# Graph network: two edge convolutions, an MLP and scan-based attention

A Trainium2 kernel in raw Bass, and a series of changes to it. Each change is traced through the code, then its result is given.

The kernel runs two graph convolutions, a per-edge MLP whose three passes are interleaved with them, and an attention stage built from running maxima and sums over edges. Each engine has its own program, in which `each` walks the groups of 512 edges, or the MLP's chunks of 1024, with a Python prologue, a `Fori` loop unrolled by four, and an epilogue. The sync engine loads and stores rows, gpsimd gathers and scatters, the tensor engine transposes and multiplies into eight PSUM banks, and the scalar and vector engines do the rest. Rotating buffers are indexed by `g.parity` or `g.slot(SLOTS)`. Order between instructions comes from named semaphore counts awaited through `wait`, `wait_fill`, `end_of` and direct `wait_ge` calls.

## The inputs

The reference program's inputs, by name, type and shape:

~~~text
x: float32 [50000, 64]
src: int32 [25000]
dst: int32 [25000]
edge_attr_2: float32 [25000, 2]
edge_attr_3: float32 [25000, 3]
L0_gnn_W1: float32 [25, 64, 64]
L0_gnn_root1: float32 [64, 64]
L0_gnn_bias1: float32 [64]
L0_gnn_W2: float32 [25, 64, 64]
L0_gnn_root2: float32 [64, 64]
L0_gnn_bias2: float32 [64]
L1_gnn_Wd1: float32 [3, 64]
L1_gnn_bd1: float32 [64]
L1_gnn_g1: float32 [64]
L1_gnn_b1: float32 [64]
L1_gnn_Wd2: float32 [64, 64]
L1_gnn_bd2: float32 [64]
L1_gnn_g2: float32 [64]
L1_gnn_b2: float32 [64]
L1_gnn_W1: float32 [64, 64]
L1_gnn_W2: float32 [64, 64]
L1_gnn_W3: float32 [64, 64]
~~~

## The kernel

This version passes the check below. Parts that the changes do not touch are left out, as marked.

~~~python
from contextlib import ExitStack
import concourse.bass as bass
from concourse import mybir
F32 = mybir.dt.float32
BF16 = mybir.dt.bfloat16
I32 = mybir.dt.int32
ALU = mybir.AluOpType
ACT = mybir.ActivationFunctionType
AX = mybir.AxisListType.X
P = 128
C = 64
K = 5
TPG = 4
EG = TPG * P
NPP = 8
NG = P * NPP
KC = 3
KO = K * C
KR = 2 * K - 1
ARENA = 15200
U = 68
ROW = 3 * U
SLOTS = 4
RESTART = -(2.0 ** 127)
SKIP = 1000000.0
EPS = 1e-5
UNROLL = 4
class Group:
    def __init__(self, h, off):
        self.h, self.off = h, off
    def __add__(self, d):
        return Group(self.h, self.off + d)
    def __sub__(self, d):
        return Group(self.h, self.off - d)
    @property
    def parity(self):
        return self.off % 2
    def times(self, per, plus=0):
        if self.h is None:
            return per * self.off + plus
        return self.h * (UNROLL * per) + (per * self.off + plus)
    def slot(self, slots):
        return self.off % slots
# ... lines 44 to 49 left out
    def within(self, n, first=0):
        return self.h is not None or first <= self.off < n
class Steps:
    def __init__(self, sem, names):
        self.sem, self.names = sem, names.split()
# ... lines 55 to 59 left out
def wait(eng, steps, g, name=None):
    value = steps.at(g, name)
    if not isinstance(value, int) or value > 0:
        eng.wait_ge(steps.sem, value)
def wait_fill(eng, sems, g, per):
    value = g.uses(per, len(sems))
    if not isinstance(value, int) or value > 0:
        eng.wait_ge(sems[g.slot(len(sems))], value)
def build(nc, a, out):
    E = a["src"].shape[0]
    N = a["x"].shape[0]
    EGROUPS = -(-E // EG)
    NGROUPS = -(-N // NG)
    assert EGROUPS == NGROUPS and EGROUPS % 2 == 1
    G = EGROUPS
    TILES = G * TPG
    MT = 2 * TPG
    MG = -(-TILES // MT)
    LAYER2 = ((0, MG - 6), (MG - 6, MG))
    TAILP = (N - (NGROUPS - 1) * NG) // NPP
# ... lines 80 to 82 left out
    REST = E % P
    with ExitStack() as ctx:
        def sb(name, shape, dt=F32):
            return ctx.enter_context(nc.sbuf_tensor(name, shape, dt))
        def sem(name):
            return ctx.enter_context(nc.semaphore(name))
        def pair(name):
            return [sem(name + "_even"), sem(name + "_odd")]
        def steps(name, names):
            return Steps(sem(name), names)
        def signals(prefix, names):
            return {n: steps(f"{prefix}_{n}", n) for n in names.split()}
        T1 = nc.dram_tensor("T1", (3 * N, U), F32, kind="Internal").ap()
        M2 = nc.dram_tensor("M2", (TILES * P + 1, C), F32, kind="Internal").ap()
        MT2 = nc.dram_tensor("MT2", (C, TILES * P), F32, kind="Internal").ap()
        B2 = nc.dram_tensor("B2", (TILES * P, 2 * C), F32, kind="Internal").ap()
        begins_d = nc.dram_tensor("begins_d", (TILES * P + 2,), BF16, kind="Internal").ap()
        ends_d = nc.dram_tensor("ends_d", (TILES * P,), BF16, kind="Internal").ap()
# ... lines 101 to 127 left out
        DT = sb("DT", [P, MG * MT // 2, P])
# ... lines 129 to 132 left out
            def __init__(self, start=0):
                self.at = start
# ... lines 135 to 179 left out
        V = conv_mem.take([P, TPG, K * C])
        ZT = [conv_mem.take([P, K, P]) for _ in (0, 1)]
        Z = [conv_mem.take([P, TPG // 2, K * P]) for _ in (0, 1)]
# ... lines 183 to 199 left out
        XT = [att_mem.take([P, EG]) for _ in (0, 1)]
# ... lines 201 to 212 left out
        PREP = 10
        COLS = len(turns)
        ROW_LOADS = 16 * 19
        MLP_WEIGHTS = 16 * (2 + 1 + 2 * len(mcol))
        WEIGHTS = 16 * (2 * (K + 4) + 6)
        bank = [ctx.enter_context(nc.psum_tensor(f"bank{i}", [P, 512], F32)) for i in range(8)]
# ... lines 219 to 235 left out
        block = ctx.enter_context(nc.Block())
        def each(eng, step, before, after, n=G, ahead=2, first=0):
            middle = first + 3
            rounds = max(0, (n - ahead - middle) // UNROLL)
            for g in range(first - before, middle):
                step(Group(None, g))
            if rounds:
                with eng.Fori(0, rounds) as h:
                    for g in range(middle, middle + UNROLL):
                        step(Group(h, g))
            for g in range(middle + UNROLL * rounds, n + after):
                step(Group(None, g))
# ... lines 248 to 256 left out
        s_mvar, s_mroot = sem("mlp_variances"), sem("mlp_roots")
        def end_of(eng, steps_, n=G):
            eng.wait_ge(steps_.sem, n * len(steps_.names))
        def conv_sems(n):
            s = {
# ... lines 262 to 272 left out
            else:
                s.update(signals("c2", "h idx et ets er"))
                s["gathered"] = [sem(f"c2_gathered_{i}") for i in range(SLOTS)]
                s["gidx"] = steps("c2_gidx", "src dst")
                s["base"] = steps("c2_base", "acc out")
                s["mstore"], s["tstore"], s["bstore"] = pair("c2_mstore"), pair("c2_tstore"), pair("c2_bstore")
            return s
        cs = {1: conv_sems(1), 2: conv_sems(2)}
        at = {
            "gathered": [sem(f"a_gathered_{i}") for i in range(SLOTS)], "scattered": [sem(f"a_scattered_{i}") for i in range(SLOTS)],
            "x1": steps("a_x1", "src dst"), "rstd": steps("a_rstd", "ln exp"),
            "bload": pair("a_bload"), "rload": pair("a_rload"), "cut": [sem(f"a_cut_{i}") for i in range(SLOTS)],
            "q": steps("a_q", "q1 q2"),
            "s1": steps("a_s1", "carry max rise"), "exp": steps("a_exp", "fall p gain d0"),
            "s2": steps("a_s2", "pv scan"), "rec": steps("a_rec", "ln exp"), "fin": steps("a_fin", "y out"),
            **signals("a", "gidx sidx xt xr ce sq var xts rt full ft run"),
        }
        def scatter_done(eng, s):
            for slot in range(SLOTS):
                eng.wait_ge(s["scattered"][slot], 16 * TPG * ((G + SLOTS - 1 - slot) // SLOTS))
        def stores_done(eng, sems, per=16):
            for par in (0, 1):
                eng.wait_ge(sems[par], per * ((G + 1 - par) // 2))
        @block.sync
        def _(sp):
            sp.wait_ge(s_mem, 3)
            for q, name in ((0, "src"), (1, "dst")):
                v = a[name]
                sp.dma_start(rows_i[:, q, 0:P], v[0:P * P].rearrange("(t p) -> t p", p=P)).then_inc(s_rows, 16)
                sp.dma_start(rows_i[0:FULL1, q, P:2 * P],
                             v[P * P:P * P + FULL1 * P].rearrange("(t p) -> t p", p=P)).then_inc(s_rows, 16)
                sp.dma_start(rows_i[FULL1:FULL1 + 1, q, P:P + REST],
                             v[E - REST:E].rearrange("(t p) -> t p", t=1)).then_inc(s_rows, 16)
            dst = a["dst"]
            sp.dma_start(rows_i[0:1, 2, 1:P], dst[0:P - 1].rearrange("(t p) -> t p", t=1)).then_inc(s_rows, 16)
            sp.dma_start(rows_i[1:P, 2, 0:P], dst[P - 1:P * P - 1].rearrange("(t p) -> t p", p=P)).then_inc(s_rows, 16)
            sp.dma_start(rows_i[0:FULL1, 2, P:2 * P],
                         dst[P * P - 1:P * P - 1 + FULL1 * P].rearrange("(t p) -> t p", p=P)).then_inc(s_rows, 16)
            sp.dma_start(rows_i[FULL1:FULL1 + 1, 2, P:P + REST],
                         dst[E - REST - 1:E - 1].rearrange("(t p) -> t p", t=1)).then_inc(s_rows, 16)
            sp.dma_start(rows_i[:, 3, 0:P], dst[1:P * P + 1].rearrange("(t p) -> t p", p=P)).then_inc(s_rows, 16)
            sp.dma_start(rows_i[0:FULL1, 3, P:2 * P],
                         dst[P * P + 1:P * P + 1 + FULL1 * P].rearrange("(t p) -> t p", p=P)).then_inc(s_rows, 16)
            sp.dma_start(rows_i[FULL1:FULL1 + 1, 3, P:P + REST - 1],
                         dst[E - REST + 1:E].rearrange("(t p) -> t p", t=1)).then_inc(s_rows, 16)
            sp.wait_ge(s_prep, PREP)
            for k, d in ((0, begins_d), (1, ends_d)):
                sp.dma_start(d[0:P * P].rearrange("(t p) -> t p", p=P), rows_r[:, k, 0:P]).then_inc(s_rst, 16)
                sp.dma_start(d[P * P:TILES * P].rearrange("(t p) -> t p", p=P),
                             rows_r[0:ROWS1, k, P:2 * P]).then_inc(s_rst, 16)
            sp.dma_start(begins_d[TILES * P:TILES * P + 2].rearrange("(t p) -> t p", t=1), pad16[0:1, :]).then_inc(s_rst, 16)
            sp.dma_start(M2[0:1, :], zero[0:1, 0:C]).then_inc(s_m0, 16)
            def node_rows(view, g):
                if g.h is None and g.off == NGROUPS - 1:
                    return view[(NGROUPS - 1) * NG:N].rearrange("(p j) c -> p j c", j=NPP), TAILP
                return view[bass.ds(g.times(NG), NG)].rearrange("(p j) c -> p j c", j=NPP), P
            def load_ends(s, n):
                wait(sp, s["agg"], n - 2)
                sp.sem_inc(sp_gate, 1)
                sp.dma_start(ends_cut[n.parity][:, :],
                             ends_d[bass.ds(n.from_end(G, EG), EG)].rearrange("(a e) -> a e", a=1).broadcast_to([C, EG]))\
                    .then_inc(s["cut"][n.parity], 16)
            sp.wait_ge(s_rst, 80)
            sp.wait_ge(s_col, COLS)
            sp.wait_ge(s_mem, 9)
            s = cs[1]
            def step1(g):
# ... lines 340 to 364 left out
            def step2(g):
# ... lines 366 to 385 left out
                if (g - 1).within(G):
                    n = g - 1
                    wait(sp, t["agg"], n)
                    sp.sem_inc(sp_gate, 1)
                    sp.dma_start(MT2[:, bass.ds(n.from_end(G, EG), EG)], agg[n.parity]).then_inc(t["tstore"][n.parity], 16)
                if (g + 1).within(G):
                    load_ends(t, g + 1)
                if g.within(G):
                    wait(sp, t["base"], g, "out")
                    sp.sem_inc(sp_gate, 1)
                    sp.dma_start(B2[bass.ds(g.from_end(G, EG), EG)].rearrange("(t p) c -> p t c", p=P),
                                 be[g.parity]).then_inc(t["bstore"][g.parity], 16)
            each(sp, step2, 1, 2)
            for name in ("mstore", "tstore", "bstore"):
                stores_done(sp, t[name])
            def step3(g):
                if (g + 2).within(G):
                    n = g + 2
                    wait(sp, at["run"], n - 2)
                    sp.sem_inc(sp_gate, 1)
                    sp.dma_start(runs[n.parity][:, :], MT2[:, bass.ds(n.times(EG), EG)]).then_inc(at["rload"][n.parity], 16)
                    wait(sp, at["s1"], n - SLOTS, "max")
                    sp.sem_inc(sp_gate, 1)
                    sp.dma_start(begins_cut[n.slot(SLOTS)][:, :],
                                 begins_d[bass.ds(n.times(EG), EG + 2)].rearrange("(a e) -> a e", a=1).broadcast_to([P, EG + 2]))\
                        .then_inc(at["cut"][n.slot(SLOTS)], 16)
                if (g + 1).within(G):
                    n = g + 1
                    wait(sp, at["x1"], n - 2, "dst")
                    sp.sem_inc(sp_gate, 1)
                    sp.dma_start(b2[n.parity], B2[bass.ds(n.times(EG), EG)].rearrange("(t p) c -> p t c", p=P))\
                        .then_inc(at["bload"][n.parity], 16)
            each(sp, step3, 2, 0, ahead=2)
        @block.gpsimd
        def _(pool):
# ... lines 421 to 424 left out
            pool.iota(rowI[:, :], pattern=[[P, TILES]], base=1, channel_multiplier=1).then_inc(s_iota, 1)
            pool.wait_ge(s_mem, 7)
            pool.wait_ge(s_rows, ROW_LOADS)
            for i in (0, 1):
                W = a[f"L0_gnn_W{i + 1}"]
# ... lines 430 to 452 left out
            def scatter(g, s, table, bound, width):
                for j in range(TPG):
                    pool.indirect_dma_start(
                        out=table,
                        out_offset=bass.IndirectOffsetOnAxis(sidx[g.slot(SLOTS)][:, j:j + 1], 0),
                        in_=srow[g.slot(SLOTS)][:, j, 0:width], in_offset=None, bounds_check=bound, oob_is_err=False,
                    ).then_inc(s["scattered"][g.slot(SLOTS)], 16)
            s = cs[1]
            def step(g):
                if (g + 3).within(G):
                    n = g + 3
                    wait(pool, s["gidx"], n)
                    wait(pool, s["ecen"], n - 2)
                    pool.sem_inc(pool_gate, 1)
                    gather(n.parity, a["x"], 0, C, s["gathered"])
                if (g - 1).within(G):
                    n = g - 1
                    if n.h is None and n.off == 0:
                        pool.wait_ge(s_zero, 16)
                    wait(pool, s["sidx"], n)
                    wait(pool, s["rowid"], n)
                    wait(pool, s["row"], n)
                    pool.sem_inc(pool_gate, 1)
                    scatter(n, s, T1, third_bound, U)
# ... lines 477 to 481 left out
            def step(g):
                n = g + 3
                if n.within(G):
                    wait(pool, t["gidx"], n, "dst")
                    wait(pool, t["base"], n - SLOTS, "acc")
                    wait(pool, t["idx"], n - SLOTS)
                    pool.sem_inc(pool_gate, 1)
                    gather(n.slot(SLOTS), T1n, 0, ROW, t["gathered"])
                    gather(n.slot(SLOTS), T1n, 1, ROW, t["gathered"])
# ... lines 491 to 494 left out
            def step(g):
                if (g + 3).within(G):
                    n = g + 3
                    wait(pool, at["gidx"], n)
                    wait(pool, at["x1"], n - SLOTS, "src")
                    pool.sem_inc(pool_gate, 1)
                    gather(n.slot(SLOTS), M2, 0, C, at["gathered"])
                if (g - 1).within(G):
                    n = g - 1
                    wait(pool, at["sidx"], n)
                    wait(pool, at["fin"], n, "out")
                    pool.sem_inc(pool_gate, 1)
                    scatter(n, at, out, out_bound, C)
# ... lines 508 to 510 left out
        def _(act):
            act.wait_ge(s_mem, 5)
            for buf, name in ((ea3, "edge_attr_3"), (ea2, "edge_attr_2")):
                v = a[name]
                act.dma_start(buf[:, 0], v[0:P * P, :].rearrange("(t p) c -> t (p c)", p=P)).then_inc(s_rows, 16)
                act.dma_start(buf[0:FULL1, 1], v[P * P:P * P + FULL1 * P, :].rearrange("(t p) c -> t (p c)", p=P))\
                    .then_inc(s_rows, 16)
                act.dma_start(buf[FULL1:FULL1 + 1, 1, 0:REST * v.shape[1]],
                              v[E - REST:E, :].rearrange("(t p) c -> t (p c)", t=1)).then_inc(s_rows, 16)
            act.wait_ge(s_mem, 7)
            for j in range(MT):
                act.dma_start(Wd1[4 * j:4 * j + 3, j, :], a["L1_gnn_Wd1"]).then_inc(s_w1, 16)
# ... lines 523 to 550 left out
            ZP = 80
# ... lines 552 to 557 left out
            def step(g):
                if (g + 2).within(MG):
                    e = g + 2
                    wait(act, m1["turn"], e - 2)
                    act.activation(e3s[e.parity][:, :].rearrange("p (t c) -> p t c", c=4),
                                   E3x[:, bass.ds(e.times(MT), MT), :], ACT.Copy).then_inc(m1["copy"].sem, 1)
                if (g + 1).within(MG):
                    e = g + 1
                    wait(act, m1["turn"], e)
                    wait(act, m1["product"], e - 2)
                    act.activation(e3T[e.parity], bank[e.parity][0:4 * MT, 0:P], ACT.Copy)\
                        .then_inc(m1["turned"].sem, 1)
                if g.h is None and g.off == 0:
                    hat_weights()
                if (g - 1).within(MG):
                    e = g - 1
                    wait(act, m1["keep"], e)
                    wait(act, m1["var"], e - 2)
                    act.activation(mq[e.parity][:, :, :], mc[:, bass.ds(e.times(MT), MT), :], ACT.Square)\
                        .then_inc(m1["square"].sem, 1)
# ... lines 578 to 580 left out
            def layer2(first, last):
                def step(g):
                    if (g + 1).within(last, first):
                        e = g + 1
                        wait(act, m2["turn"], e)
                        wait(act, m2["product"], e - 2)
                        act.activation(mg[e.parity], bank[e.parity][:, :], ACT.Gelu, scale=mcol["g1"][:, :],
                                       bias=mcol["b1"][:, :]).then_inc(m2["gelu"].sem, 1)
                    if g.within(last, first):
                        wait(act, m2["keep"], g)
                        wait(act, m2["var"], g - 2)
                        act.activation(mq[g.parity][:, :, :], mc[:, bass.ds(g.times(MT), MT), :], ACT.Square)\
                            .then_inc(m2["square"].sem, 1)
                each(act, step, 1, 0, last, first=first)
            layer2(*LAYER2[0])
            def conv(n):
                s = cs[n]
                def step(g):
# ... lines 599 to 607 left out
                    if n == 1 and (g - 1).within(G):
                        e = g - 1
                        wait_fill(act, s["scattered"], e - SLOTS, 16 * TPG)
                        act.activation(sidx[e.slot(SLOTS)][:, :], back_tiles_of(thirdI, e), ACT.Copy)\
                            .then_inc(s["sidx"].sem, 1)
                        act.activation(srow[e.slot(SLOTS)][:, :, C], back_tiles_of(rowI, e), ACT.Copy)\
                            .then_inc(s["rowid"].sem, 1)
# ... lines 615 to 667 left out
            def copy_gidx(g):
                wait_fill(act, at["gathered"], g - SLOTS, 16 * TPG)
                act.activation(gidx[g.slot(SLOTS)][:, 0:TPG], tiles_of(idxI, g), ACT.Copy).then_inc(at["gidx"].sem, 1)
            for i in range(SLOTS):
                wait_fill(act, cs[2]["gathered"], Group(None, G - SLOTS + i), 32 * TPG)
            end_of(act, cs[2]["idx"])
            for g in range(SLOTS):
                copy_gidx(Group(None, g))
            act.wait_ge(s_mvar, 2)
            act.activation(mst[:, 2, :], mst[:, 1, :], ACT.Sqrt).then_inc(s_mroot, 1)
            def step(g):
                wait(act, m3["turn"], g)
                act.activation(DT[:, bass.ds(g.times(MT // 2), MT // 2), :],
                               bank[g.parity][:, :].rearrange("p (t e) -> p t e", e=P), ACT.Gelu,
                               scale=mcol["g2"][:, :], bias=mcol["b2"][:, :]).then_inc(m3["gelu"].sem, 1)
            each(act, step, 0, 0, MG)
            act.preload_act_table_set("natural_log_exp_and_others")
            end_of(act, m3["gelu"], MG)
            def step(g):
                if (g + 2).within(G):
                    e = g + 2
                    wait_fill(act, at["rload"], e, 16)
                    wait(act, at["full"], e - 1)
                    act.activation(bank[1][0:C, :], runs[e.parity][:, :], ACT.Copy).then_inc(at["run"].sem, 1)
                if (g - 1).within(G):
                    e = g - 1
                    wait_fill(act, at["scattered"], e - SLOTS, 16 * TPG)
                    act.activation(sidx[e.slot(SLOTS)][:, :], tiles_of(outI, e), ACT.Copy).then_inc(at["sidx"].sem, 1)
                if (g - 1).within(G):
                    e = g - 1
                    wait(act, at["rt"], e)
                    wait(act, at["fin"], e - 2, "out")
                    act.activation(rec[e.parity][:, :, :], output[:, :, 0, :], ACT.Ln).then_inc(at["rec"].sem, 1)
                    wait(act, at["rec"], e, "ln")
                    act.activation(rec[e.parity][:, :, :], rec[e.parity][:, :, :], ACT.Exp, scale=-1.0)\
                        .then_inc(at["rec"].sem, 1)
                if (g + 1).within(G):
                    e = g + 1
                    wait(act, at["xt"], e)
                    wait(act, at["ce"], e - 1)
                    act.activation(XR[:, :], bank[0][:, :], ACT.Copy).then_inc(at["xr"].sem, 1)
                if (g + 3).within(G, SLOTS):
                    copy_gidx(g + 3)
                if g.within(G):
                    rise = decay = bank[2 + g.parity]
                    wait(act, at["s1"], g, "rise")
                    wait(act, at["s2"], g - 1, "scan")
                    act.activation(pp[:, :], rise[:, :], ACT.Relu, scale=-1.0).then_inc(at["exp"].sem, 1)
                    wait(act, at["exp"], g, "fall")
                    act.activation(pp[:, :], pp[:, :], ACT.Exp, scale=-1.0).then_inc(at["exp"].sem, 1)
                    act.activation(decay[:, :], rise[:, :], ACT.Relu).then_inc(at["exp"].sem, 1)
                    wait(act, at["exp"], g, "gain")
                    act.activation(decay[:, :], decay[:, :], ACT.Exp, scale=-1.0).then_inc(at["exp"].sem, 1)
                if (g + 1).within(G):
                    e = g + 1
                    wait(act, at["ce"], e)
                    wait(act, at["var"], e - 1)
                    act.activation(squares, bank[0][:, :], ACT.Square).then_inc(at["sq"].sem, 1)
                if (g + 1).within(G):
                    e = g + 1
                    wait(act, at["var"], e)
                    wait(act, at["xts"], e - 1)
                    act.activation(rstd[:, :], bank[7][:, :], ACT.Ln, bias=eps_col[:, :]).then_inc(at["rstd"].sem, 1)
                    wait(act, at["rstd"], e, "ln")
                    act.activation(rstd[:, :], rstd[:, :], ACT.Exp, scale=-0.5).then_inc(at["rstd"].sem, 1)
            each(act, step, 3, 1, ahead=3)
        @block.tensor
        def _(pe):
# ... lines 736 to 743 left out
            def step(g):
                if (g + 1).within(MG):
                    e = g + 1
                    wait(pe, m1["copy"], e)
                    wait(pe, m1["turned"], e - 2)
                    pe.sem_inc(pe_gate, 1)
                    pe.transpose(bank[e.parity][0:4 * MT, 0:P], e3s[e.parity][:, :], ident[:, :])\
                        .then_inc(m1["turn"].sem, 1)
                if g.within(MG):
                    wait(pe, m1["turned"], g)
                    wait(pe, m1["keep"], g - 2)
                    pe.sem_inc(pe_gate, 1)
                    pe.matmul(bank[2 + g.parity][:, :], e3T[g.parity], Wd1[:, :, :].rearrange("k t c -> k (t c)"),
                              start=True, stop=True).then_inc(m1["product"].sem, 1)
            each(pe, step, 1, 0, MG)
            def turn_chunk(g, s, mx):
                wait(pe, s["norm"], g)
                wait(pe, s["gelu"], g - 2)
                for q in range(MT // 2):
                    tr = pe.transpose(bank[g.parity][:, q * P:q * P + P], mx[g.parity][:, q * P:q * P + P],
                                      ident[:, :])
                tr.then_inc(s["turn"].sem, 1)
            def layer2(first, last):
                def step(g):
                    if (g + 1).within(last, first):
                        turn_chunk(g + 1, m2, mx)
                    if g.within(last, first):
                        wait(pe, m2["gelu"], g)
                        wait(pe, m2["keep"], g - 2)
                        for q in range(MT // 2):
                            mm = pe.matmul(bank[2 + g.parity][:, q * P:q * P + P], mg[g.parity][:, q * P:q * P + P],
                                           Wd2[:, :, :].rearrange("k t c -> k (t c)"), start=True, stop=True)
                        mm.then_inc(m2["product"].sem, 1)
# ... lines 777 to 779 left out
            def conv(n):
                s = cs[n]
                def turn_z(g, j):
# ... lines 783 to 788 left out
                    for c in range(chunks):
                        tr = pe.transpose(bank[j % 2][:, c * P:c * P + P],
                                          Z[g.parity][:, j // 2, (first + c) * P:(first + c + 1) * P], ident[:, :])
                    tr.then_inc(s["turn"].sem, 1)
                def product_pair(g, q):
                    def part(r, chunk, weights, rows, start, stop):
# ... lines 795 to 807 left out
                def turn_messages(e):
# ... lines 809 to 811 left out
                    for j in range(TPG):
                        tr = pe.transpose(bank[4][0:C, j * P:j * P + P], msg[:, j, :], ident[:, :])
                    tr.then_inc(s["mt"].sem, 1)
                def turn_nodes(g):
                    wait(pe, s["xn"], g)
# ... lines 817 to 821 left out
                    for q in range(4):
                        tr = pe.transpose(bank[6][:, q * P:q * P + P],
                                          nh[:, 2 * q:2 * q + 2, :].rearrange("p t c -> p (t c)"), ident[:, :])
                    tr.then_inc(s["npe"].sem, 1)
                def node_roots(g):
                    wait(pe, s["nts"], g)
# ... lines 828 to 835 left out
                def turn_ends(g):
# ... lines 837 to 839 left out
                    for j in range(TPG):
                        tr = pe.transpose(bank[6][:, j * P:j * P + P],
                                          (lnc, lnq)[g.parity][:, 2 * j:2 * j + 2, :].rearrange("p t c -> p (t c)"), ident[:, :])
                    tr.then_inc(s["et"].sem, 1)
                def end_roots(g):
                    wait(pe, s["ets"], g)
# ... lines 846 to 850 left out
                def turn_back(e):
# ... lines 852 to 854 left out
                    for j in range(TPG):
                        tr = pe.transpose(bank[5][:, j * C:j * C + C], agg[e.parity][:, j * P:j * P + P],
                                          ident[0:C, 0:C])
                    tr.then_inc(s["at"].sem, 1)
                def step(g):
                    if g.within(G):
                        product_pair(g, 0)
                        if n == 2:
                            turn_ends(g)
                        turn_z(g, 2)
                    if (g - 1).within(G):
                        turn_messages(g - 1)
                    if g.within(G):
                        turn_z(g, 3)
                        if n == 2:
                            end_roots(g)
                        turn_nodes(g)
                    if (g + 1).within(G):
                        turn_z(g + 1, 0)
                    if g.within(G):
                        product_pair(g, 1)
                    if (g + 1).within(G):
                        turn_z(g + 1, 1)
                    if g.within(G):
                        node_roots(g)
                    if (g - 1).within(G):
                        turn_back(g - 1)
# ... lines 882 to 896 left out
            def step(g):
                if g.within(G):
                    wait(pe, at["xts"], g)
                    for b, W in ((2, Wqk), (4, Wv)):
                        pe.matmul(bank[b + g.parity][:, :], W[:, :, :].rearrange("p t c -> p (t c)"),
                                  XT[g.parity][:, :], start=False, stop=True, skip_group_check=True)\
                            .then_inc(at["q"].sem, 1)
                if (g + 1).within(G):
                    e = g + 1
                    wait(pe, at["x1"], e, "dst")
                    wait(pe, at["xts"], e - 1)
                    pe.sem_inc(pe_gate, 1)
                    rows = x1[e.slot(SLOTS)].rearrange("p (t e) c -> p t (e c)", e=2)
                    for j in range(TPG):
                        tr = pe.transpose(bank[0][:, j * P:j * P + P], rows[:, j], ident[:, :])
                    tr.then_inc(at["xt"].sem, 1)
                    offsets(e, 2, "s2", "scan")
                    wait(pe, at["xr"], e)
                    pe.matmul(bank[0][:, :], centre[:, :], XR[:, :], start=True, stop=True).then_inc(at["ce"].sem, 1)
                    offsets(e, 4, "s2", "pv")
                    wait(pe, at["sq"], e)
                    wait(pe, at["rstd"], e - 1, "ln")
                    pe.sem_inc(pe_gate, 1)
                    pe.matmul(bank[7][:, :], means[:, :], squares, start=True, stop=True).then_inc(at["var"].sem, 1)
                if (g + 2).within(G):
                    e = g + 2
                    wait(pe, at["full"], e)
                    wait(pe, at["x1"], e - 1, "dst")
                    wait(pe, at["rstd"], e - 1, "ln")
                    pe.sem_inc(pe_gate, 1)
                    for j in range(TPG):
                        tr = pe.transpose(bank[7][:, j * C:j * C + C], full[e.parity][:, j * P:j * P + P],
                                          ident[0:C, 0:C])
                    tr.then_inc(at["ft"].sem, 1)
                if g.within(G):
                    wait(pe, at["s2"], g, "scan")
                    wait(pe, at["fin"], g - 1, "y")
                    pe.sem_inc(pe_gate, 1)
                    for j in range(TPG):
                        tr = pe.transpose(bank[6][:, j * P:j * P + P], sums[g.parity][:, j * P:j * P + P],
                                          ident[:, :])
                    tr.then_inc(at["rt"].sem, 1)
            each(pe, step, 2, 0)
        @block.vector
        def _(dve):
            V_ = nc.vector
            V_.memset(pad16[:, :], 0.0)
            for t in srow:
                V_.memset(t[:, :, C:U], 0.0)
            V_.memset(rows_i[:, 0], 0).then_inc(s_mem, 1)
            V_.memset(rows_i[:, 1], int(SKIP)).then_inc(s_mem, 1)
            V_.memset(rows_i[:, 2:4], -1).then_inc(s_mem, 1)
            V_.memset(ea2[:, :, :], 0.0).then_inc(s_mem, 1)
            V_.memset(ea3[:, :, :], 0.0).then_inc(s_mem, 1)
            for t in (root[0][:, :], root[1][:, :],
                      Wd1[:, :, :], Wd2[:, :, :], Wv[:, :, :], spread[:, :, :]):
# ... lines 953 to 955 left out
            V_.memset(knots[:, K:K + 1], 1.0)
            V_.memset(E3x[:, :, :], 1.0).then_inc(s_mem, 1)
            V_.memset(zero[:, :], 0.0).then_inc(s_mem, 1)
            n = 0
            def prep(ins):
                nonlocal n
                ins.then_inc(s_prep, 1)
                n += 1
            dve.wait_ge(s_rows, ROW_LOADS)
            dve.wait_ge(s_mem, 7)
            prep(V_.tensor_copy(rows_f[:, 0], rows_i[:, 0]))
            prep(V_.tensor_scalar(rows_f[:, 1], rows_i[:, 1], float(N - 1), None, ALU.min))
# ... lines 968 to 1001 left out
            def as_chunk(t):
                return t.rearrange("p (t c) -> p t c", c=C)
            def var(g, s):
                wait(dve, s["square"], g)
                V_.tensor_reduce(mst[:, 0, bass.ds(g.times(MT), MT)], mq[g.parity][:, :, :], AX, ALU.add)\
                    .then_inc(s["var"].sem, 1)
            def roots(s, n):
                end_of(dve, s["var"], MG)
                V_.tensor_scalar(mst[:, 1, :], mst[:, 0, :], 1.0 / C, EPS, ALU.mult, ALU.add).then_inc(s_mvar, 1)
                dve.wait_ge(s_mroot, n)
                V_.reciprocal(mst[:, 1, :], mst[:, 2, :]).then_inc(s_mem, 1)
                dve.wait_ge(s_mem, 9 + n)
            def norm(g, s, mx):
                wait(dve, s["turn"], g - 2)
# ... lines 1016 to 1018 left out
            def set_up():
# ... lines 1020 to 1036 left out
                for i in (0, 1):
                    V_.memset(nx[i][:, :, C:U], 0.0)
                    V_.memset(no[i][:, :, C:U], 0.0)
                V_.memset(agg[1], 0.0).then_inc(s_mem, 1)
                V_.memset(jst[:, :, :], 1.0).then_inc(s_mem, 1)
                dve.wait_ge(s_mem, 9)
            def step(g):
                if g.within(MG):
                    wait(dve, m1["product"], g)
                    V_.tensor_copy(chunk_of(mc, g), as_chunk(bank[2 + g.parity][:, :]))\
                        .then_inc(m1["keep"].sem, 1)
                if (g - 1).within(MG):
                    var(g - 1, m1)
                if g.h is None and g.off == 2:
                    set_up()
# ... lines 1052 to 1054 left out
                def step(g):
                    if (g + 2).within(last, first):
                        norm(g + 2, m2, mx)
                    if g.within(last, first):
                        wait(dve, m2["product"], g)
                        V_.tensor_tensor(chunk_of(mc, g), as_chunk(bank[2 + g.parity][:, :]),
                                         bd2[:, :, :].broadcast_to([P, MT, C]), ALU.add).then_inc(m2["keep"].sem, 1)
                    if (g - 1).within(last, first):
                        var(g - 1, m2)
# ... lines 1064 to 1205 left out
                def step(g):
                    now, ahead = g.within(G), (g + 1).within(G)
                    e = g + 2
                    stats = n == 1 and (e.within(G) or ahead)
                    def roots():
                        if stats:
                            wait(dve, s["root"], e)
                            V_.reciprocal(jy, jt).then_inc(s["norm"].sem, 1)
                    if now and n == 1:
                        node_in(g)
                    if ahead and n == 1:
                        scaled(g + 1)
                    if now:
                        weigh(g, 0)
                    if ahead and n == 2:
                        sum_ends(g + 1)
                    if stats:
                        sums(e)
                    if ahead:
                        spread_z(g + 1, 0)
                    if stats:
                        mean(e)
                    if ahead:
                        spread_z(g + 1, 1)
                    if stats:
                        centre_rows(e)
                    if now:
                        weigh(g, 1)
                        if n == 2:
                            node_in(g)
                    if (g - 1).within(G):
                        scan(g - 1)
                    if now and n == 2:
                        base_out(g)
                    if stats:
                        variances(e)
                    if ahead:
                        spread_z(g + 1, 2)
                    if stats:
                        plus_eps(e)
                    if now:
                        weigh(g, 2)
                    if ahead:
                        spread_z(g + 1, 3)
                    if now:
                        weigh(g, 3)
                    roots()
                    if now:
                        add_pairs(g)
                        add_quads(g)
                        add_last(g)
                        node_out(g)
                each(dve, step, 2, 1)
            dve.wait_ge(s_w, WEIGHTS)
            dve.wait_ge(s_hat, 2 * K + 3)
            conv(1)
            end_of(dve, cs[1]["comb"])
            layer2(*LAYER2[1])
            end_of(dve, m2["var"], MG)
            conv(2)
            roots(m2, 2)
            each(dve, lambda g: norm(g, m3, mx3), 0, 0, MG)
            V_.memset(held[1][:, EG:EG + 1], RESTART).then_inc(s_mem, 1)
            V_.memset(full[1][:, EG - 1:EG], 0.0).then_inc(s_mem, 1)
            V_.memset(sums[1][:, EG - 1:EG], 0.0).then_inc(s_mem, 1)
            dve.wait_ge(s_mem, 14)
            s1, s2, fin = at["s1"], at["s2"], at["fin"]
            def hold_full(g):
                wait(dve, at["run"], g)
                wait_fill(dve, at["cut"], g, 16)
                wait(dve, at["ft"], g - 2)
                wait(dve, at["full"], g - 1)
                V_.tensor_tensor_scan(full[g.parity][:, :], begins_cut[g.slot(SLOTS)][0:C, 0:EG], bank[1][0:C, :],
                                      full[1 - g.parity][:, EG - 1:EG], ALU.add, ALU.max).then_inc(at["full"].sem, 1)
            def x1_ends(g):
                wait_fill(dve, at["gathered"], g, 16 * TPG)
                wait_fill(dve, at["bload"], g, 16)
                X = x1[g.slot(SLOTS)].rearrange("p (t e) c -> p t e c", e=2)
                wait(dve, fin, g - SLOTS, "out")
                V_.tensor_tensor(X[:, :, 1, :], gath[g.slot(SLOTS)][:, :, 0, 0:C], b2[g.parity][:, :, 0:C], ALU.add)\
                    .then_inc(at["x1"].sem, 1)
                wait(dve, at["ft"], g)
                V_.tensor_tensor(X[:, :, 0, :], bank[7][:, 0:TPG * C].rearrange("p (t c) -> p t c", c=C),
                                 b2[g.parity][:, :, C:2 * C], ALU.add).then_inc(at["x1"].sem, 1)
            def normalise(g):
                wait(dve, at["rstd"], g, "exp")
                wait(dve, at["q"], g - 2, "q2")
                V_.scalar_tensor_tensor(out=XT[g.parity][:, :], in0=bank[0][:, :], scalar=0.0, in1=rstd[:, :],
                                        op0=ALU.max, op1=ALU.mult).then_inc(at["xts"].sem, 1)
            def next_cut(g):
                return begins_cut[g.slot(SLOTS)][:, 1:EG + 1]
            def running_max(g):
                now, before = held[g.parity], held[1 - g.parity]
                wait(dve, s1, g - 1, "rise")
                V_.tensor_copy(now[:, 0:1], before[:, EG:EG + 1]).then_inc(s1.sem, 1)
                wait(dve, s1, g, "carry")
                wait(dve, at["q"], g, "q1")
                V_.tensor_tensor_scan(now[:, 1:EG + 1], bank[2 + g.parity][:, :], next_cut(g), now[:, 0:1],
# ... lines 1304 to 1312 left out
            def running_sums(g):
                wait(dve, s2, g, "pv")
                wait(dve, at["exp"], g, "d0")
                wait(dve, at["rt"], g - 2)
                V_.tensor_tensor_scan(sums[g.parity][:, :], bank[2 + g.parity][:, :], pp[:, :], sums[1 - g.parity][:, EG - 1:EG],
                                      ALU.mult, ALU.add).then_inc(s2.sem, 1)
            def finish(g):
                wait(dve, at["rec"], g, "exp")
                r = rec[g.parity]
                V_.tensor_tensor(r[:, :, :], r[:, :, :], output[:, :, 1, :], ALU.mult).then_inc(fin.sem, 1)
                wait(dve, fin, g, "y")
                wait_fill(dve, at["scattered"], g - SLOTS, 16 * TPG)
                V_.tensor_tensor(srow[g.slot(SLOTS)][:, :, 0:C], r[:, :, :],
                                 x1[g.slot(SLOTS)].rearrange("p (t e) c -> p t e c", e=2)[:, :, 0, :], ALU.add)\
                    .then_inc(fin.sem, 1)
            def step(g):
                now = g.within(G)
                if now:
                    normalise(g)
                if (g + 1).within(G):
                    x1_ends(g + 1)
                if now:
                    running_max(g)
                    above_held(g)
                if (g - 1).within(G):
                    finish(g - 1)
                if (g + 2).within(G):
                    hold_full(g + 2)
                if now:
                    weigh_values(g)
                    running_sums(g)
            each(dve, step, 2, 1)
_INS = ["x", "src", "dst", "edge_attr_2", "edge_attr_3", "L0_gnn_W1", "L0_gnn_root1", "L0_gnn_bias1", "L0_gnn_W2",
        "L0_gnn_root2", "L0_gnn_bias2", "L1_gnn_Wd1", "L1_gnn_bd1", "L1_gnn_g1", "L1_gnn_b1", "L1_gnn_Wd2",
        "L1_gnn_bd2", "L1_gnn_g2", "L1_gnn_b2", "L1_gnn_W1", "L1_gnn_W2", "L1_gnn_W3"]
def kernel(**inputs):
# ... lines 1349 to 1354 left out
    for name in _INS:
        v = _np.ascontiguousarray(inputs[name])
        arrays[f"in_{name}_dram"] = v
        args[name] = nc.dram_tensor(f"in_{name}_dram", v.shape, _mybir.dt.from_np(v.dtype), kind="ExternalInput").ap()
    shape = arrays["in_x_dram"].shape
    out = nc.dram_tensor("out_0_dram", shape, _mybir.dt.float32, kind="ExternalOutput").ap()
# ... lines 1361 to 1364 left out
~~~

## The check

Each version is built for the chip and then run in the instruction-level simulator with its race detector on. The run must end, and the outputs must be finite and agree with the reference within bounds. A version can fail by a data race (a PSUM bank conflict among them), a semaphore race, a deadlock, NaN or inf, wrong values, a read of memory that it has not written, or a refusal by the build. The simulator fills memory that was never written with NaN and refuses most reads of bytes that still belong to an earlier tile.

## Change 1, to the kernel above

This one passes the check and is taken as given; a later change starts from it.

~~~diff
--- before.py
+++ after.py
@@ -285,7 +285,7 @@
             "q": steps("a_q", "q1 q2"),
             "s1": steps("a_s1", "carry max rise"), "exp": steps("a_exp", "fall p gain d0"),
             "s2": steps("a_s2", "pv scan"), "rec": steps("a_rec", "ln exp"), "fin": steps("a_fin", "y out"),
-            **signals("a", "gidx sidx xt xr ce sq var xts rt full ft run"),
+            **signals("a", "gidx sidx xt xr ce sq var xts rt full ft"),
         }
         def scatter_done(eng, s):
             for slot in range(SLOTS):
@@ -401,7 +401,7 @@
             def step3(g):
                 if (g + 2).within(G):
                     n = g + 2
-                    wait(sp, at["run"], n - 2)
+                    wait(sp, at["full"], n - 2)
                     sp.sem_inc(sp_gate, 1)
                     sp.dma_start(runs[n.parity][:, :], MT2[:, bass.ds(n.times(EG), EG)]).then_inc(at["rload"][n.parity], 16)
                     wait(sp, at["s1"], n - SLOTS, "max")
@@ -682,13 +682,7 @@
                                scale=mcol["g2"][:, :], bias=mcol["b2"][:, :]).then_inc(m3["gelu"].sem, 1)
             each(act, step, 0, 0, MG)
             act.preload_act_table_set("natural_log_exp_and_others")
-            end_of(act, m3["gelu"], MG)
             def step(g):
-                if (g + 2).within(G):
-                    e = g + 2
-                    wait_fill(act, at["rload"], e, 16)
-                    wait(act, at["full"], e - 1)
-                    act.activation(bank[1][0:C, :], runs[e.parity][:, :], ACT.Copy).then_inc(at["run"].sem, 1)
                 if (g - 1).within(G):
                     e = g - 1
                     wait_fill(act, at["scattered"], e - SLOTS, 16 * TPG)
@@ -922,10 +916,9 @@
                     e = g + 2
                     wait(pe, at["full"], e)
                     wait(pe, at["x1"], e - 1, "dst")
-                    wait(pe, at["rstd"], e - 1, "ln")
                     pe.sem_inc(pe_gate, 1)
                     for j in range(TPG):
-                        tr = pe.transpose(bank[7][:, j * C:j * C + C], full[e.parity][:, j * P:j * P + P],
+                        tr = pe.transpose(bank[1][:, j * C:j * C + C], full[e.parity][:, j * P:j * P + P],
                                           ident[0:C, 0:C])
                     tr.then_inc(at["ft"].sem, 1)
                 if g.within(G):
@@ -1271,11 +1264,11 @@
             dve.wait_ge(s_mem, 14)
             s1, s2, fin = at["s1"], at["s2"], at["fin"]
             def hold_full(g):
-                wait(dve, at["run"], g)
+                wait_fill(dve, at["rload"], g, 16)
                 wait_fill(dve, at["cut"], g, 16)
                 wait(dve, at["ft"], g - 2)
                 wait(dve, at["full"], g - 1)
-                V_.tensor_tensor_scan(full[g.parity][:, :], begins_cut[g.slot(SLOTS)][0:C, 0:EG], bank[1][0:C, :],
+                V_.tensor_tensor_scan(full[g.parity][:, :], begins_cut[g.slot(SLOTS)][0:C, 0:EG], runs[g.parity][:, :],
                                       full[1 - g.parity][:, EG - 1:EG], ALU.add, ALU.max).then_inc(at["full"].sem, 1)
             def x1_ends(g):
                 wait_fill(dve, at["gathered"], g, 16 * TPG)
@@ -1285,7 +1278,7 @@
                 V_.tensor_tensor(X[:, :, 1, :], gath[g.slot(SLOTS)][:, :, 0, 0:C], b2[g.parity][:, :, 0:C], ALU.add)\
                     .then_inc(at["x1"].sem, 1)
                 wait(dve, at["ft"], g)
-                V_.tensor_tensor(X[:, :, 0, :], bank[7][:, 0:TPG * C].rearrange("p (t c) -> p t c", c=C),
+                V_.tensor_tensor(X[:, :, 0, :], bank[1][:, 0:TPG * C].rearrange("p (t c) -> p t c", c=C),
                                  b2[g.parity][:, :, C:2 * C], ALU.add).then_inc(at["x1"].sem, 1)
             def normalise(g):
                 wait(dve, at["rstd"], g, "exp")
~~~

## Change 2, to the kernel above

~~~diff
--- before.py
+++ after.py
@@ -1271,21 +1271,21 @@
             dve.wait_ge(s_mem, 14)
             s1, s2, fin = at["s1"], at["s2"], at["fin"]
             def hold_full(g):
-                wait(dve, at["run"], g)
+                wait_fill(dve, at["rload"], g, 16)
                 wait_fill(dve, at["cut"], g, 16)
                 wait(dve, at["ft"], g - 2)
                 wait(dve, at["full"], g - 1)
-                V_.tensor_tensor_scan(full[g.parity][:, :], begins_cut[g.slot(SLOTS)][0:C, 0:EG], bank[1][0:C, :],
+                V_.tensor_tensor_scan(full[g.parity][:, :], begins_cut[g.slot(SLOTS)][0:C, 0:EG], runs[g.parity][:, :],
                                       full[1 - g.parity][:, EG - 1:EG], ALU.add, ALU.max).then_inc(at["full"].sem, 1)
             def x1_ends(g):
                 wait_fill(dve, at["gathered"], g, 16 * TPG)
                 wait_fill(dve, at["bload"], g, 16)
-                X = x1[g.slot(SLOTS)].rearrange("p (t e) c -> p t e c", e=2)
-                wait(dve, fin, g - SLOTS, "out")
+                X = x1[g.parity].rearrange("p (t e) c -> p t e c", e=2)
+                wait(dve, fin, g - 2, "out")
                 V_.tensor_tensor(X[:, :, 1, :], gath[g.slot(SLOTS)][:, :, 0, 0:C], b2[g.parity][:, :, 0:C], ALU.add)\
                     .then_inc(at["x1"].sem, 1)
                 wait(dve, at["ft"], g)
-                V_.tensor_tensor(X[:, :, 0, :], bank[7][:, 0:TPG * C].rearrange("p (t c) -> p t c", c=C),
+                V_.tensor_tensor(X[:, :, 0, :], bank[1][:, 0:TPG * C].rearrange("p (t c) -> p t c", c=C),
                                  b2[g.parity][:, :, C:2 * C], ALU.add).then_inc(at["x1"].sem, 1)
             def normalise(g):
                 wait(dve, at["rstd"], g, "exp")
~~~

The change makes `hold_full` wait on `rload` and scan `runs`, and makes `x1_ends` write `x1[g.parity]`, wait for `fin` of `g - 2`, and read `bank[1]`. Two things are to be checked: whether `x1[g.parity]` is the buffer that the tensor engine and `finish` read for group `g`, and whether `bank[1]` holds the transposes counted by `at["ft"]` when `x1_ends` reads it.

`x1_ends` now fills `x1[g.parity]`, while the tensor engine reads `x1[e.slot(SLOTS)]` and `finish` reads `x1[g.slot(SLOTS)]`. Group 2 is written to entry 0 and read from entry 2. Its wait is also unmeetable: in vector step 1, `x1_ends(2)` wants `fin` of group 0, and `finish(0)` stands later in that same step.

`at["ft"]` counts transposes that still go to `bank[7]`, so `bank[1]` does not hold them when `x1_ends` reads it. Group 0's read needs `ft` of 0, which comes only after `full` of 0.

A third place is reached sooner. The scalar engine still copies `runs` into `bank[1][0:C, :]`, group 0 at `g = -2` and group 1 at `g = -1`, with no activation between. The second Copy waits for `rload` and for `full` of 0. That count used to require `run` of 0, the first Copy's completion; now `hold_full(0)` requires only `rload` and `cut`. `full` can reach 1 with the first Copy unfinished, so two writes of the same bytes are unordered: a data race.

Verdict: it fails with a data race.

Result: the version failed with a data race.

~~~text
RaceCondition: Single-core race (core 0)
WRITE(bank1) without proper synchronization with prior op WRITE(bank1) which is Activation instruction #1284, but this WRITE is only synchronized with Activation instructions through #1283.
Prior Instruction I-3280 : ACT Activation wait:S[a_rload_even]>=16 out=[dt.float32@bank1_set:[[512, 64], [1, 512]]] in=[dt.float32@arena_set+3072:[[15200, 64], [1, 512]], 0, 1, 0] func=ActivationFunctionType.Copy  update:S[a_run]++1
Current Instruction I-3283 : ACT Activation wait:S[a_full]>=1 out=[dt.float32@bank1_set:[[512, 64], [1, 512]]] in=[dt.float32@arena_set+3584:[[15200, 64], [1, 512]], 0, 1, 0] func=ActivationFunctionType.Copy  update:S[a_run]++1
~~~

## Change 3, on top of change 1

~~~diff
--- before.py
+++ after.py
@@ -288,14 +288,14 @@
             **signals("a", "gidx sidx xt xr ce sq var xts rt full ft"),
         }
         def scatter_done(eng, s):
-            for slot in range(SLOTS):
-                eng.wait_ge(s["scattered"][slot], 16 * TPG * ((G + SLOTS - 1 - slot) // SLOTS))
+            for par in (0, 1):
+                eng.wait_ge(s["scattered"][par], 16 * TPG * ((G + 1 - par) // 2))
         def stores_done(eng, sems, per=16):
             for par in (0, 1):
                 eng.wait_ge(sems[par], per * ((G + 1 - par) // 2))
         @block.sync
         def _(sp):
-            sp.wait_ge(s_mem, 3)
+            sp.wait_ge(s_mem, 5)
             for q, name in ((0, "src"), (1, "dst")):
                 v = a[name]
                 sp.dma_start(rows_i[:, q, 0:P], v[0:P * P].rearrange("(t p) -> t p", p=P)).then_inc(s_rows, 16)
@@ -315,6 +315,13 @@
                          dst[P * P + 1:P * P + 1 + FULL1 * P].rearrange("(t p) -> t p", p=P)).then_inc(s_rows, 16)
             sp.dma_start(rows_i[FULL1:FULL1 + 1, 3, P:P + REST - 1],
                          dst[E - REST + 1:E].rearrange("(t p) -> t p", t=1)).then_inc(s_rows, 16)
+            for buf, name in ((ea2, "edge_attr_2"), (ea3, "edge_attr_3")):
+                v = a[name]
+                sp.dma_start(buf[:, 0], v[0:P * P, :].rearrange("(t p) c -> t (p c)", p=P)).then_inc(s_rows, 16)
+                sp.dma_start(buf[0:FULL1, 1], v[P * P:P * P + FULL1 * P, :].rearrange("(t p) c -> t (p c)", p=P))\
+                    .then_inc(s_rows, 16)
+                sp.dma_start(buf[FULL1:FULL1 + 1, 1, 0:REST * v.shape[1]],
+                             v[E - REST:E, :].rearrange("(t p) c -> t (p c)", t=1)).then_inc(s_rows, 16)
             sp.wait_ge(s_prep, PREP)
             for k, d in ((0, begins_d), (1, ends_d)):
                 sp.dma_start(d[0:P * P].rearrange("(t p) -> t p", p=P), rows_r[:, k, 0:P]).then_inc(s_rst, 16)
~~~

The change makes `scatter_done` wait on two parity entries of `scattered`, raises the sync engine's `s_mem` wait to 5, and adds sync-queue loads of `ea2` and `ea3`. Two things are to be checked: whether `s["scattered"][0]` and `s["scattered"][1]` reach the counts awaited, and whether `s_rows` at `ROW_LOADS` means every load has landed, with no two unordered loads writing `ea2` or `ea3`.

`scatter` increments `s["scattered"][g.slot(SLOTS)]`, spread over four entries, 64 per group. The slice `dst[1:P * P + 1]` needs at least 16385 edges, so `G` is at least 33. At 33, entry 0 collects 64 * 9 = 576, while `scatter_done` asks it for 64 * 17 = 1088. Any caller would stop there for good; the calls are not among the printed lines, and the loads below stand at the head of their programs.

`ROW_LOADS` is 16 * 19: thirteen sync loads and six on the scalar queue. Six more make 25 loads, so 304 can be reached with six still in flight.

`s_mem` at 5 covers the memsets of `ea2` and `ea3`. The scalar engine also waits for 5, then loads both buffers. The new sync loop writes the same slices, `buf[:, 0]` first, and neither queue waits on `s_rows` before these loads. The Trainium skill ("DMA: Bandwidth & Descriptors") orders transfers only by an awaited completion. Both writers carry the same bytes, so this overlap alone should not alter values on a chip, but `ea2` has two unordered writes at the kernel's start: a data race.

Verdict: it fails with a data race.

Result: the version failed with a data race.

~~~text
RaceCondition: Single-core race (core 0)
WRITE(arena) without proper synchronization with prior op WRITE(arena) that updates rows_loaded to 128, but this WRITE only waited on rows_loaded >= 0. Both are SDMA packets (numbered per (queue, engine) ring, over the whole run, in the order their producers registered them): prior is packets on HWDGE queue of Activation (qActDynamicHW) engines 0,1,2,3,4,5,6,7,8,9,10,11,12,13,14,15 (#3 on engine 0); current is packets on HWDGE queue of SP (qSPDynamicHW) engines 0,1,2,3,4,5,6,7,8,9,10,11,12,13,14,15 (#13 on engine 0): different DMA queues, and nothing but a waited semaphore orders packets acros [cut]
[cut]
~~~

## Change 4, to the kernel above

~~~diff
--- before.py
+++ after.py
@@ -401,7 +401,7 @@
             def step3(g):
                 if (g + 2).within(G):
                     n = g + 2
-                    wait(sp, at["run"], n - 2)
+                    wait(sp, at["full"], n - 2)
                     sp.sem_inc(sp_gate, 1)
                     sp.dma_start(runs[n.parity][:, :], MT2[:, bass.ds(n.times(EG), EG)]).then_inc(at["rload"][n.parity], 16)
                     wait(sp, at["s1"], n - SLOTS, "max")
~~~

The change makes `step3` on the sync engine wait for `at["full"]` of group `n - 2`, instead of `at["run"]`, before it refills `runs[n.parity]`. Two things are to be checked: whether `at["full"]` of `n - 2` implies that the `ACT.Copy` of that group has finished reading `runs[n.parity]`, and whether that count can be reached without any load queued behind the wait.

`runs[n.parity]` was last filled for group `n - 2`, and its reader is the `ACT.Copy` of that group, which increments `run` on completion. `hold_full(n - 2)` begins with `wait(dve, at["run"], g)`, and its scan then increments `full`. A count of `n - 1` on `full` therefore stands behind `n - 1` finished Copies, and the refill cannot overtake the read. For `n = 0` and `n = 1` the group is negative and nothing is awaited; `n = 2` waits for one scan.

In `step3(g)` the new wait is for `full` of group `g`. The vector engine issues that scan at its step `g - 2`. There `hold_full(g)` needs `run` of `g`, which needs `rload` of `g`, and `cut` of `g`; both loads are issued in `step3(g - 2)`. The earlier `x1_ends(g - 1)` needs `bload` of `g - 1`, also from `step3(g - 2)`. `ft` of `g - 2` comes from transposes waiting for `full` of `g - 2`. Every load behind that count was issued at least two sync steps before the wait, so the circle does not close and each refill stays ordered.

Verdict: it passes the check.

Result: the version passed the check.
